# A change to a kernel

A Trainium2 kernel in raw Bass. Each change is traced through the code before it is run; then its result is given, and at the end why.

## The inputs

From the reference program:

~~~python
kernel_name = 'mk_hybrid_d2_jaxref_r8_3f3c28'
~~~

The reference program's inputs, by name, type and shape:

~~~text
L0_attn_a_x: float32 [4, 1024, 128]
L0_attn_a_W_in: float32 [128, 128]
L0_attn_a_b_in: float32 [128]
L0_attn_a_log_A: float32 [16, 8]
L0_attn_a_B_p: float32 [16, 8]
L0_attn_a_C_p: float32 [16, 8]
L0_attn_a_W_out: float32 [128, 128]
L0_attn_a_b_out: float32 [128]
L0_attn_a_gamma: float32 [128]
L0_attn_a_beta: float32 [128]
L0_attn_b_Wq: float32 [128, 128]
L0_attn_b_bq: float32 [128]
L0_attn_b_Wk: float32 [128, 128]
L0_attn_b_bk: float32 [128]
L0_attn_b_Wv: float32 [128, 128]
L0_attn_b_bv: float32 [128]
L0_ffn_gate: float32 [128, 8]
L0_ffn_experts_w1: float32 [8, 128, 512]
L0_ffn_experts_w2: float32 [8, 512, 128]
L0_ffn_experts_w3: float32 [8, 128, 512]
L1_attn_a_Wq: float32 [128, 128]
L1_attn_a_bq: float32 [128]
L1_attn_a_Wk: float32 [128, 128]
L1_attn_a_bk: float32 [128]
L1_attn_a_Wv: float32 [128, 128]
L1_attn_a_bv: float32 [128]
L1_attn_a_Wp: float32 [128, 128]
L1_attn_a_bp: float32 [128]
L1_attn_a_rel_bias_table: float32 [32, 16]
L1_attn_b_w_qkv: float32 [128, 3072]
L1_attn_b_w_out: float32 [1024, 128]
L1_attn_b_ln_g: float32 [128]
L1_attn_b_ln_b: float32 [128]
L1_attn_b_mem_beta: float32 [1, 16, 1, 1]
L1_ffn_w_router: float32 [128, 4]
L1_ffn_w_v: float32 [4, 128, 1024]
L1_ffn_w_proj: float32 [4, 512, 128]
~~~

## The kernel

This version passes the check below. Parts that the changes do not touch are left out, as marked.

~~~python
from contextlib import ExitStack
import concourse.bass as bass
from concourse import mybir
F32 = mybir.dt.float32
U32 = mybir.dt.uint32
I32 = mybir.dt.int32
ALU = mybir.AluOpType
ACT = mybir.ActivationFunctionType
AX_X = mybir.AxisListType.X
P = 128
BATCH, SEQ = 4, 1024
NT = BATCH * SEQ // P
# ... lines 13 to 19 left out
    def sb(self, name, shape, dt=F32):
        return self.ctx.enter_context(self.nc.sbuf_tensor(f"{self.prefix}_{name}", shape, dt))
    def ps(self, name, shape, dt=F32):
# ... lines 23 to 45 left out
def bl(ap, n):
    return ap.unsqueeze(2).to_broadcast([ap.shape[0], ap.shape[1], n])
# ... lines 48 to 51 left out
class Norm:
# ... lines 53 to 60 left out
    def dve_rstd(self, dve):
        dve.wait_ge(self.std_ready, 1)
        self.nc.vector.reciprocal(self.RS[:], self.std[:]).then_inc(self.rs_ready, 1)
        dve.wait_ge(self.rs_ready, 1)
    def dve_rows(self, c):
        for k in range(CT):
            n = c * CT + k
            last = self.nc.vector.tensor_scalar(self.xn[:, k, :], tile_of(self.g.X, n),
                                                tile_of(self.g.MV, n)[:, 0:1], self.RS[:, bass.ds(n, 1)],
                                                ALU.subtract, ALU.mult)
# ... lines 71 to 73 left out
        last = nc.vector.bn_stats(raw[:, k, :], tile_of(g.X, c * CT + k))
    ch.link(last)
    for k in range(CT):
        last = nc.vector.bn_aggr(g.mv4[:, k, :], raw[:, k, :])
    ch.link(last)
    return nc.vector.tensor_copy(g.MV[:, bass.ds(c * CT, CT), :], g.mv4[:])
def ssm_layer(nc, g, x, w_in_t, b_in, log_a, b_p, c_p, w_out_t, b_out, gamma, beta):
    with ExitStack() as ctx:
# ... lines 82 to 101 left out
        made, params_turned, params_ready, e_ready, setup = (s.sem(n) for n in ("made", "params_turned", "params_ready", "e_ready", "setup"))
# ... lines 103 to 110 left out
        with nc.Block() as block:
# ... lines 112 to 211 left out
            def _(pe):
# ... lines 213 to 224 left out
                def output_bias(c):
                    if c >= 2:
                        pe.wait_ge(z_ready, c - 1)
                    nc.tensor.matmul(ps_o[c % 2][:], g.ones[0:1, :], bc(brow[:], CT),
                                     start=True, stop=False, skip_group_check=True)
                def output(c):
                    pe.wait_ge(y_ready, c + 1)
                    for k in range(CT):
                        last = nc.tensor.matmul(ps_o[c % 2][:, k, :], y[:, c % 2, k * P:k * P + P], woc[:], start=False, stop=True,
                                                skip_group_check=True)
# ... lines 235 to 256 left out
            def _(dve):
# ... lines 258 to 266 left out
                def input_scale(k):
                    lo, hi = GROUPS[k][0] * CT, GROUPS[k][1] * CT
                    dve.wait_ge(std_in, k + 1)
                    nc.vector.reciprocal(RS[:, lo:hi], std[:, lo:hi]).then_inc(rs_in, 1)
                    dve.wait_ge(rs_in, k + 1)
                    nc.vector.scalar_tensor_tensor(NB[:, lo:hi], g.MV[:, lo:hi, 0], -1.0, RS[:, lo:hi], ALU.mult, ALU.mult).then_inc(nb_in, 1)
                def constants():
# ... lines 274 to 277 left out
                    nc.vector.reciprocal(cols[:, 4:5], cols[:, 7:8]).then_inc(setup, 1)
# ... lines 279 to 300 left out
                def output_scale(c):
# ... lines 302 to 304 left out
                    nc.vector.reciprocal(ro[:, c % 2, :], so[:, c % 2, :]).then_inc(ro_ready, 1)
# ... lines 306 to 351 left out
def expert_layer(nc, g, name, experts, top, weights, gate_w, up_of, down, result=None):
# ... lines 353 to 356 left out
    SLOTS = K + E - 1
# ... lines 358 to 362 left out
    with ExitStack() as ctx:
# ... lines 364 to 389 left out
        held, past_mid, tok, second, spare = (s.sb(n, [P, SLOTS]) for n in ("held", "past_mid", "tok", "second", "spare"))
# ... lines 391 to 401 left out
        ps = s.ps("ps", [P, 8, 512])
# ... lines 403 to 405 left out
        names = ("std_ready", "made", "steps_made", "later_ready", "ids_ready", "chain", "xn_ready", "xn_stored", "xn_turned", "xt_ready",
                 "gate_ready", "lg_ready", "lg_copied", "lg_turned", "hots_ready", "ranks_ready", "gap_ready", "ex_ready", "tiles_ready", "signs_ready", "halves_ready", "coded_ready", "summed", "sums_ready", "codes_ready", "experts_ready", "table_ready", "place_ready",
                 "up_copied", "x_turned", "xst_ready", "g_ready", "u_ready", "silu_ready", "hid_ready", "y_ready", "y_copied",
                 "first_added", "pool_first", "weighted", "x_ready", "x_added")
        S = {n: s.sem(n) for n in names}
# ... lines 411 to 422 left out
        with nc.Block() as block:
            @block.sync
            def _(sp):
# ... lines 426 to 435 left out
                if result is not None:
                    for c in range(NC_):
                        if pool_adds(c):
                            sp.wait_ge(S["x_ready"], c + 1 if top == 2 else c // 2 + 1)
# ... lines 440 to 444 left out
            def _(pool):
# ... lines 446 to 469 left out
                pool.sem_inc(S["made"], 1)
# ... lines 471 to 488 left out
                for c in range(NC_):
                    if pool_adds(c):
# ... lines 491 to 500 left out
                        nc.gpsimd.tensor_tensor(xc, xc, got[:, top - 1, c * CT:c * CT + CT, :], ALU.add).then_inc(S["x_ready"], 1)
            @block.scalar
            def _(act):
# ... lines 504 to 536 left out
                def up_weights(n):
                    e = nc.values_load(table_e[0:1, n:n + 1], engines=(mybir.EngineType.Activation,), min_val=0, max_val=E - 1,
                                       skip_runtime_bounds_check_because="table_e counts the experts that end before a slot and is cut at E - 1 by VectorE")
                    if n >= WS:
                        act.wait_ge(S["u_ready"], n - WS + 1)
# ... lines 542 to 560 left out
            def _(pe):
# ... lines 562 to 612 left out
                def up(n, first, bank):
                    for j in range(IB):
                        last = nc.tensor.matmul(ps[:, bank, j * P:j * P + P], up_w[:, n % WS, first + j * P:first + j * P + P], xst[:, n % 2, :], start=True, stop=True)
# ... lines 616 to 627 left out
                for n in range(SLOTS):
# ... lines 629 to 635 left out
                    up(n, CHUNK, 2 + n % 2).then_inc(S["u_ready"], 1)
# ... lines 637 to 644 left out
            def _(dve):
                ch = Chain(dve, S["chain"])
                dve.wait_ge(S["std_ready"], 1)
                ch.link(nc.vector.reciprocal(rstd[:], std[:]))
                for c in range(NC_):
                    for t in range(c * CT, c * CT + CT):
                        last = nc.vector.tensor_scalar(xn[:, t, :], g.X[:, t, :], g.MV[:, t, 0:1], rstd[:, t:t + 1], ALU.subtract, ALU.mult)
# ... lines 652 to 656 left out
                for b in range(2):
                    dve.wait_ge(S["lg_turned"], b + 1)
                    half = slice(b * (NT // 2), b * (NT // 2) + NT // 2)
                    for r in range(top):
                        here = lg[:, half] if r else ps_l[:, half]
                        if r:
                            ch.link(nc.vector.scalar_tensor_tensor(lg[:, half], hot[:, 0, half], -3.0e38, ps_l[:, half], ALU.mult, ALU.add))
                        ch.link(nc.vector.tensor_reduce(best[:, r, half], here, AX_X, ALU.max))
                        ch.link(nc.vector.tensor_tensor(is_best[:, half], here, bl(best[:, r, half], E), ALU.is_equal))
                        ch.link(nc.vector.tensor_tensor(is_best[:, half], is_best[:, half], bc(countdown[:], NT // 2), ALU.mult))
                        ch.link(nc.vector.tensor_reduce(first[:, half], is_best[:, half], AX_X, ALU.max))
                        ch.link(nc.vector.tensor_tensor(hot[:, r, half], bc(countdown[:], NT // 2), bl(first[:, half], E), ALU.is_equal))
                if top == 2:
                    nc.vector.tensor_tensor(hots[:], hot[:, 0], hot[:, 1], ALU.add).then_inc(S["hots_ready"], 1)
                    nc.vector.tensor_tensor(wsum[:], best[:, 1], best[:, 0], ALU.subtract).then_inc(S["gap_ready"], 1)
# ... lines 672 to 679 left out
                ch.link(nc.vector.tensor_scalar(tiles[:], tiles[:], HALF, None, ALU.subtract))
                ch.link(nc.vector.tensor_tensor_scan(done[:], g.ones[:, 0:E], tiles[:], 0.0, ALU.mult, ALU.add))
                nc.vector.tensor_tensor(rank[:], upto[:], ps_rank, ALU.add)
                ch.link(nc.vector.scalar_tensor_tensor(start[:], done[:], -63.5 / P, tiles[:], ALU.add, ALU.subtract))
                ch.link(nc.vector.scalar_tensor_tensor(rank[:], bl(start[:], NT), float(P), rank[:], ALU.mult, ALU.add))
# ... lines 685 to 689 left out
                ch.link(nc.vector.tensor_scalar(tile_no[:], tile_no[:], HALF, None, ALU.subtract))
# ... lines 691 to 694 left out
                for k in range(K):
                    times = code_twice if by_vector(k) else code
                    nc.vector.tensor_scalar(coded[:, k, :], slot_hf[:], tile_all[:, k:k + 1], times[:, k % NT:k % NT + 1], ALU.is_equal, ALU.mult).then_inc(S["coded_ready"], 1)
                    if by_vector(k):
                        nc.vector.tensor_scalar(signs[:, k, :], col_id[:], rows_of[:, k:k + 1], 0.5, ALU.is_lt, ALU.subtract).then_inc(S["halves_ready"], 1)
                ch.link(nc.vector.tensor_tensor(past[:], bl(slot_id[0:1, :], E), bc(done[0:1], SLOTS), ALU.is_ge))
# ... lines 701 to 711 left out
                ch.link(nc.vector.scalar_tensor_tensor(tok[:], held[:], float(MID), past_mid[:], ALU.add, ALU.add))
                nc.vector.tensor_copy(token_at[:], tok[:]).then_inc(S["table_ready"], 1)
                ch.link(nc.vector.scalar_tensor_tensor(spare[:], held[:], 0.0, spare_row[:], ALU.is_equal, ALU.mult))
                if top == 2:
                    ch.link(nc.vector.tensor_scalar(second[:], codes[:, 1], 0.0, float(TOKENS), ALU.not_equal, ALU.mult))
                    ch.link(nc.vector.tensor_tensor(tok[:], tok[:], second[:], ALU.add))
                nc.vector.tensor_tensor(result_at[:], tok[:], spare[:], ALU.add).then_inc(S["place_ready"], 1)
                if top == 2:
                    dve.wait_ge(S["ex_ready"], 1)
                    ch.link(nc.vector.tensor_scalar_add(wsum[:], ex[:], 1.0))
                    ch.link(nc.vector.reciprocal(w_all[:, 0, :], wsum[:]))
                    ch.link(nc.vector.tensor_tensor(w_all[:, 1, :], w_all[:, 0, :], ex[:], ALU.mult))
                def hidden(n):
                    dve.wait_ge(S["silu_ready"], n + 1)
                    dve.wait_ge(S["u_ready"], n + 1)
# ... lines 727 to 750 left out
                def measure(c):
                    if pool_adds(c):
                        dve.wait_ge(S["x_ready"], c + 1 if top == 2 else c // 2 + 1)
# ... lines 754 to 768 left out
def landmark_layer(nc, g, wq, bq, wk, bk, wv, bv):
# ... lines 770 to 775 left out
    with ExitStack() as ctx:
# ... lines 777 to 792 left out
        loaded, made, spread = (s.sem(n) for n in ("loaded", "made", "spread"))
# ... lines 794 to 802 left out
        with nc.Block() as block:
# ... lines 804 to 809 left out
            def _(pool):
# ... lines 811 to 819 left out
                def row(n):
# ... lines 821 to 823 left out
                    last = nc.gpsimd.tensor_scalar(xn[:, c % 4, k, :], g.X[:, n, :], g.MV[:, n, 0:1], RS[:, n:n + 1], ALU.subtract, ALU.mult)
# ... lines 825 to 864 left out
            def _(pe):
# ... lines 866 to 879 left out
                def sum_tile(n):
                    b, t = n // TB, n % TB
                    bank = ps_sum[:, b % 2, :]
# ... lines 883 to 886 left out
                    nc.tensor.matmul(bank[:, 0:P], kk[:, n % 4, :], k3[:, n % 4, :], start=(t == 0), stop=(t == TB - 1), skip_group_check=True)
                    nc.tensor.matmul(bank[0:LM, P:2 * P], avg[:, WIN - PER * t:WIN - PER * t + LM], kk[:, n % 4, :],
                                     start=False, stop=(t == TB - 1), skip_group_check=True)
# ... lines 890 to 943 left out
            def _(dve):
                dve.wait_ge(std_ready, 1)
                nc.vector.reciprocal(RS[:], std[:]).then_inc(rstd_ready, 1)
                dve.wait_ge(rstd_ready, 1)
                for c in range(AHEAD):
                    for k in range(CT):
                        n = c * CT + k
                        last = nc.vector.tensor_scalar(xn[:, c, k, :], g.X[:, n, :], g.MV[:, n, 0:1], RS[:, n:n + 1], ALU.subtract, ALU.mult)
# ... lines 952 to 963 left out
                def weigh(n):
                    dve.wait_ge(exp_ready, n + 1)
                    nc.vector.reciprocal(rs[:, n, :], sums[:, n, :]).then_inc(rs_ready, 1)
# ... lines 967 to 1017 left out
def causal_layer(nc, g, wq, bq, wk, bk, wv, bv, wp, bp, table, wq_sw, bq_sw, wk_sw, bk_sw, rope, onehot):
    H, D = 16, 8
    TB = SEQ // P
    NP = 3
    KD = NP * NP * D
# ... lines 1023 to 1025 left out
    U = BATCH * NG
    SCALE = 1.0 / D ** 0.5
# ... lines 1028 to 1046 left out
    def halves_of(b):
        return [slice(0, CHUNK), slice(CHUNK, SEQ)] if b == 0 else [slice(0, SEQ)]
# ... lines 1049 to 1052 left out
    def walk(turn_x=idle, project=idle, split=idle, values=idle, turn_bias=idle, stack=idle, top=idle, join=idle, lower=idle,
# ... lines 1054 to 1088 left out
        for u in range(U):
            b, gr = u // NG, u % NG
            for bi in range(NB):
# ... lines 1092 to 1117 left out
                if b + 1 < BATCH:
# ... lines 1119 to 1133 left out
        turn_y(BATCH - 1, n + 1)
        out(BATCH - 1, n + 2)
    with ExitStack() as ctx:
# ... lines 1137 to 1153 left out
        vp = s.sb("vp", [P, 2, TB, H, D + 1])
# ... lines 1155 to 1167 left out
        ps = s.ps("ps", [P, 8, 512])
        dram_bias = nc.dram_tensor("scratch_bias", (H, 384), F32).ap()
        dram_toeplitz = nc.dram_tensor("scratch_toeplitz", (H, P, W2), F32).ap()
        dram_pieces = [nc.dram_tensor("scratch_q_piece", (2, NP, D, H, SEQ), BF).ap(), nc.dram_tensor("scratch_k_piece", (2, D, NP, H, SEQ), BF).ap()]
# ... lines 1172 to 1200 left out
        with nc.Block() as block:
            @block.sync
            def _(sp):
# ... lines 1204 to 1223 left out
                def stack(u):
# ... lines 1225 to 1229 left out
                    heads = slice(gr * G4, gr * G4 + G4)
                    q_rows = dram_pieces[0][b % 2].rearrange("a d h t -> (a d) h t")[:, heads]
                    k_rows = dram_pieces[1][b % 2].rearrange("d c h t -> (d c) h t")[:, heads]
                    sp.dma_start(stacks[0:KD, u % 3, 0], q_rows.unsqueeze(1).to_broadcast([NP * D, NP, G4, SEQ])).then_inc(stacks_loaded[u % 3], 16)
                    for a in range(NP):
                        sp.dma_start(stacks[a * NP * D:(a + 1) * NP * D, u % 3, 1], k_rows).then_inc(stacks_loaded[u % 3], 16)
# ... lines 1236 to 1248 left out
            def _(pool):
# ... lines 1250 to 1257 left out
                nc.gpsimd.memset(vp[:, :, :, :, D:D + 1], 1.0).then_inc(filled, 1)
# ... lines 1259 to 1262 left out
                def split(b, side):
# ... lines 1264 to 1273 left out
                    nc.gpsimd.tensor_tensor(full[:], full[:], piece[:, 0, :], ALU.subtract).then_inc(rest1, 1)
# ... lines 1275 to 1277 left out
                    nc.gpsimd.tensor_tensor(piece[:, 2, :], full[:], piece[:, 1, :], ALU.subtract).then_inc(piece3, 1)
                for b in range(BATCH):
                    if b:
                        pool.wait_ge(xt_ready, b)
                        for k in range(TB):
                            t = b * TB + k
                            last = nc.gpsimd.tensor_scalar(xn[:, k, :], g.X[:, t, :], g.MV[:, t, 0:1], norm_rs[:, t:t + 1], ALU.subtract, ALU.mult)
# ... lines 1285 to 1292 left out
            def _(act):
                nc.scalar.activation(norm_std[:], g.MV[:, :, 1], ACT.Sqrt, bias=g.eps[:, 0:1]).then_inc(std_ready, 1)
                def turn_bias(gr, n):
                    heads = slice(gr * G4 // 2, gr * G4 // 2 + G4 // 2)
# ... lines 1297 to 1319 left out
                def values(b, n):
                    act.wait_ge(slot_filled, n + 1)
                    nc.scalar.activation(vp[:, b % 2, :, :, 0:D], slot(n).rearrange("p a (t h d) -> p (a t) h d", t=CT, d=D), ACT.Copy).then_inc(vp_ready, 1)
# ... lines 1323 to 1351 left out
            def _(pe):
# ... lines 1353 to 1409 left out
                def scores(u, bi, j0):
# ... lines 1411 to 1419 left out
                    for j in range(j0, j0 + 2):
# ... lines 1421 to 1423 left out
                        last = nc.tensor.matmul(ps[:, tile_bank(i), lo - c0:hi - c0], stacks[:, u % 3, 1, j, kt * P:kt * P + P], stacks[:, u % 3, 0, j, lo:hi],
                                                start=True, stop=(lo == mid or by_vector(bi, j)), skip_group_check=True)
                        if lo < mid and not by_vector(bi, j):
                            for k in range(NP):
                                last = nc.tensor.matmul(ps[:, tile_bank(i), lo - c0:mid - c0], ident_bf[:], bias_kp[:, k, (u % NG * G4 + j) // 2, lo - kt * P:mid - kt * P],
                                                        start=False, stop=(k == NP - 1), skip_group_check=True)
                        last.then_inc(st_ready, 1)
                def products(u, bi):
# ... lines 1432 to 1440 left out
                    for j in range(G4):
                        i = u * NS + bi * G4 + j
                        pe.wait_ge(p_ready, i + 1)
                        nc.tensor.matmul(ps[32 * j:32 * j + D + 1, 7, lo - c0:hi - c0], vp[:, b % 2, kt, gr * G4 + j, :], pt[:, i % 8, lo - c0:hi - c0],
                                         start=(kt == 0), stop=(kt == 4 * q4 + 3), skip_group_check=True).then_inc(pv_done, 1)
# ... lines 1446 to 1468 left out
            def _(dve):
# ... lines 1470 to 1472 left out
                nc.vector.reciprocal(norm_rs[:], norm_std[:]).then_inc(rs_ready, 1)
                dve.wait_ge(rs_ready, 1)
                def turn_x(b, n):
                    if b == 0:
                        for t in range(TB):
                            last = nc.vector.tensor_scalar(xn[:, t, :], g.X[:, t, :], g.MV[:, t, 0:1], norm_rs[:, t:t + 1], ALU.subtract, ALU.mult)
# ... lines 1479 to 1506 left out
                def split(b, side, part):
                    if b:
                        return
                    for h, cols in enumerate(halves_of(b)):
                        if part == 1:
                            dve.wait_ge(piece1, pieces_made(b, side, h))
                            nc.vector.tensor_tensor(full[:, cols], full[:, cols], piece[:, 0, cols], ALU.subtract).then_inc(rest1, 1)
                        if part == 3:
                            dve.wait_ge(piece2, pieces_made(b, side, h))
                            dve.wait_ge(rest1, pieces_made(b, side, h))
                            nc.vector.tensor_tensor(piece[:, 2, cols], full[:, cols], piece[:, 1, cols], ALU.subtract).then_inc(piece3, 1)
# ... lines 1518 to 1521 left out
                def turn_bias(gr, n):
                    heads = slice(gr * G4 // 2, gr * G4 // 2 + G4 // 2)
                    turned = slot_row(n).rearrange("p (h r w) -> p r h w", r=2, w=W2)
                    dve.wait_ge(bias_copied, 2 * gr + 2)
                    nc.vector.tensor_tensor(bias_rest[:, gr], turned[:, 0], bias_kp[:, 0, heads], ALU.subtract).then_inc(bias_rest1, 1)
# ... lines 1527 to 1529 left out
                    nc.vector.tensor_tensor(bias_kp[:, 2, heads], bias_rest[:, gr], bias_kp[:, 1, heads], ALU.subtract).then_inc(bias_split, 1)
# ... lines 1531 to 1560 left out
                def lower(u, n):
# ... lines 1562 to 1566 left out
                    ch.mark(nc.vector.scalar_tensor_tensor(m_rest[:], turned, -1.0, m_piece[:, 0, :], ALU.mult, ALU.subtract))
# ... lines 1568 to 1570 left out
                    nc.vector.tensor_tensor(m_piece[:, 2, :], m_rest[:], m_piece[:, 1, :], ALU.subtract).then_inc(mp_ready, 1)
                def gather_y(u, n):
# ... lines 1573 to 1577 left out
                    ch.link(nc.vector.reciprocal(yrs[:], turned[:, :, :, D]))
                    nc.vector.tensor_tensor(yy[:, :, gr * G4 * D:gr * G4 * D + G4 * D].rearrange("p t (j d) -> p t j d", d=D),
                                            turned[:, :, :, 0:D], yrs[:].unsqueeze(3).to_broadcast([P, TB, G4, D]), ALU.mult).then_inc(yy_ready, 1)
                    dve.wait_ge(yy_ready, u + 1)
                    dve.sem_inc(slot_free[n % 2], 1)
                def out(b, n):
                    dve.wait_ge(slot_filled, n + 1)
                    dve.wait_ge(x_biased, b + 1)
                    xb = g.X[:, b * TB:b * TB + TB, :]
                    nc.vector.tensor_tensor(xb, slot_row(n).rearrange("p (t d) -> p t d", t=TB), xb, ALU.add).then_inc(x_added, 1)
                    dve.wait_ge(x_added, b + 1)
                    dve.sem_inc(slot_free[n % 2], 1)
                    if b == BATCH - 1:
                        for k in range(TB + 1):
                            row_stats(b, k)
                def row_stats(b, k):
                    if k < TB:
                        nc.vector.bn_stats(raw[:, k, :], g.X[:, b * TB + k, :]).then_inc(stats_made, 1)
                    if 1 <= k <= TB:
                        dve.wait_ge(stats_made, b * TB + k)
                        nc.vector.bn_aggr(g.MV[:, b * TB + k - 1, :], raw[:, k - 1, :])
                walk(turn_x=turn_x, project=project, split=split, top=top, values=values, turn_bias=turn_bias, join=join, lower=lower, scores=scores, gather_y=gather_y, out=out, row_stats=row_stats)
        s.clear()
def memory_layer(nc, g, wq, wk, wv, w_out, ln_g, ln_b, mem_beta, rope):
    H, D, SEG = 16, 64, 32
    W = SEQ // SEG
    QH = 4
    NQ = H // QH
# ... lines 1606 to 1612 stand in the diff
    GROUP = 4 * NQ
    with ExitStack() as ctx:
        s = Scope(nc, ctx, "im")
        norm = Norm(nc, g, s)
        w2 = s.sb("w2", [P, 2, H // 2, P])
        wv_s = s.sb("wv", [P, H * D])
        wo = s.sb("wo", [P, H // 2, P])
        lncol = s.sb("lncol", [P, 2])
        cs = s.sb("cs", [P, 2, SEG])
        mask = s.sb("mask", [P, PB, SEG])
        gate = s.sb("gate", [P, 3, H])
        xn = s.sb("xn2", [P, 2, CT, P])
        XT = s.sb("xt_all", [P, W, BATCH * SEG])
        ee, rr, below = s.sb("ee", [P, 4 * P]), s.sb("rr", [P, 4 * P]), s.sb("below", [P, 4 * P])
        t1, t2, mates = s.sb("t1", [P, 4 * P]), s.sb("t2", [P, 2, 4 * P]), s.sb("mates", [P, 2, 4 * P])
# ... lines 1628 to 1633 stand in the diff
        s1 = s.sb("s1", [P, QH, SEG])
        pe_, pn, pt = s.sb("pe_", [P, QH, SEG]), s.sb("pn", [P, QH, SEG]), s.sb("pt", [P, QH, SEG])
        pt_e = s.sb("pt_e", [P, 2, QH, BATCH, SEG])
        own, share, own_g = s.sb("own", [P, BATCH, SEG]), s.sb("share", [P, H]), s.sb("own_g", [P, NQ, QH, BATCH, SEG])
        nm, sm, rs = s.sb("nm", [P, QH]), s.sb("sm", [P, 2, QH]), s.sb("rs", [P, QH])
        m1 = s.sb("m1", [P, 2, QH, D])
        oT = s.sb("ot", [P, 2, H // 2, BATCH, 4, SEG])
        raw = s.sb("raw", [P, BATCH, 6])
        ps = s.ps("ps", [P, 8, 512])
        b_qk, b_lift = ps[:, 2, :], ps[:, 3, :]
        b_up = ps[:, UP:UP + BATCH, 0:PB * E1]
        b_ot = ps[:, UP:UP + PB, OT:OT + P]
        b_out = ps[:, UP + 2:UP + 4, OT:OT + 2 * P].rearrange("p c (d f) -> p c d f", f=P)
# ... lines 1647 to 1655 stand in the diff
            return ap.rearrange("p (e k) d -> p e k d", e=2)
        def over(ap, n):
# ... lines 1658 to 1664 stand in the diff
        parts = [(i, PB * q) for i in range(W // 4) for q in range(NQ)]
        products, added_in, stats_in = {}, {}, {}
        for p, (i, first) in enumerate(parts):
            for b in range(BATCH):
                slot = GROUP * (i + 1) + 4 + (2 * first + b) // (1 if i < W // 4 - 2 else 2)
                if i == W // 4 - 1:
                    slot = N + 1 + first // PB
                products.setdefault(slot, []).append((p, b))
            added_in[slot + 1] = p
            if p % NQ == NQ - 1 and i < W // 4 - 1:
                for b in range(BATCH):
                    stats_in[slot + 2 + b] = (i, b)
        adds_by = [sum(at <= k for at in added_in) for k in range(N + 7)]
        def idle(*_):
            pass
        with nc.Block() as block:
            @block.sync
            def _(sp):
                sp.dma_start(lncol[:, 0:1], ln_g.rearrange("(p a) -> p a", a=1)).then_inc(S["rows_loaded"], 16)
                sp.dma_start(lncol[:, 1:2], ln_b.rearrange("(p a) -> p a", a=1)).then_inc(S["rows_loaded"], 16)
                sp.dma_start(gate[:, 0, :], mem_beta.rearrange("a h b c -> (a h b c)").partition_broadcast(P)).then_inc(S["gate_loaded"], 16)
                for i, m in enumerate((wq, wk)):
                    sp.dma_start(w2[:, i], m.rearrange("d (n f) -> d n f", f=P)).then_inc(S["loaded"], 16)
                sp.dma_start(cs[:], rope).then_inc(S["loaded"], 16)
                sp.dma_start(wv_s[:], wv).then_inc(S["loaded"], 16)
                sp.dma_start(wo[:], w_out.rearrange("(n f) d -> f n d", f=P)).then_inc(S["loaded"], 16)
                for k in range(N):
                    sp.wait_ge(S["t2_ready"], k + 1)
                    if k >= 2:
# ... lines 1694 to 1699 stand in the diff
                for b in range(BATCH):
                    pool.wait_ge(S["made"], b + 1)
                    nc.gpsimd.affine_select(out=mask[32 * b:32 * b + 32], in_=mask[32 * b:32 * b + 32], compare_op=ALU.is_ge, fill=-1.0e30,
                                            base=0, pattern=[[0, PB], [-1, SEG]], channel_multiplier=1).then_inc(S["made"], 1)
                pool.wait_ge(S["made"], 5)
                nc.gpsimd.memset(mem[:], 0.0).then_inc(S["made"], 1)
                pool.wait_ge(S["made"], 6)
                nc.gpsimd.memset(mem[:, :, :, :, D:E1], 1.0e-6).then_inc(S["made"], 1)
                pool.wait_ge(S["made"], 7)
                nc.gpsimd.memset(uu[:, :, :, D:E1], -1.0).then_inc(S["made"], 1)
                pool.wait_ge(S["made"], 8)
                nc.gpsimd.memset(own[:], 0.0).then_inc(S["made"], 1)
                for b in range(BATCH):
# ... lines 1713 to 1718 stand in the diff
                        shape = [P, PB, BATCH, SEG]
                        gated = nc.gpsimd.tensor_tensor(own_g[:, q, e * PB:e * PB + PB], own[:].unsqueeze(1).to_broadcast(shape),
                                                        share[:, q * QH + e:q * QH + QH:2].unsqueeze(2).unsqueeze(3).to_broadcast(shape), ALU.mult)
                gated.then_inc(S["own_gated"], 1)
                pool.wait_ge(S["own_gated"], 1)
                def spread(j):
                    pool.wait_ge(S["pt_ready"], j + 1)
                    if j >= 2:
                        pool.wait_ge(S["weighed"], j - 1)
                    shape = [P, QH, BATCH, SEG]
                    nc.gpsimd.tensor_tensor(pt_e[:, j % 2], pt[:].unsqueeze(2).to_broadcast(shape), own_g[:, j % NQ], ALU.mult).then_inc(S["pte_ready"], 1)
# ... lines 1730 to 1737 stand in the diff
                    pool.wait_ge(S["ab_used"], k + 1)
                    pool.wait_ge(mates_ready[k % 2], 32 * (k // 2 + 1))
                    nc.gpsimd.tensor_tensor(rope_qk[:, k % 2].rearrange("p a b -> p (a b)"), t1[:], mates[:, k % 2, :], ALU.subtract).then_inc(S["rope_ready"], 1)
                def features(k):
                    pool.wait_ge(S["below_exp"], k + 1)
                    if k >= 3:
                        pool.wait_ge(S["recalled"], k - 2)
                    nc.gpsimd.tensor_tensor(el[:, k % 3].rearrange("p a b -> p (a b)"), ee[:], rr[:], ALU.add).then_inc(S["el_ready"], 1)
                for k in range(N + 3):
                    if k < N:
                        features(k)
                    if 0 <= k - 3 < N:
                        spread(k - 3)
                    if 0 <= k - 3 < LEARNED:
                        surprise(k - 3)
                    if k < N:
                        rotate(k)
            @block.scalar
            def _(act):
                norm.act_std(act)
                act.wait_ge(S["rows_loaded"], 32)
                for c in range(2 * BATCH):
                    b, h = c // 2, c % 2
                    act.wait_ge(S["turned"], c + 1)
                    nc.scalar.activation(XT[:, h * 16:h * 16 + 16, b * SEG:b * SEG + SEG], ps[:, 2 + c % 2, :].rearrange("p (w t) -> p w t", t=SEG), ACT.Identity,
                                         scale=lncol[:, 0:1], bias=lncol[:, 1:2]).then_inc(S["xt_ready"], 1)
                act.wait_ge(S["gate_loaded"], 16)
                nc.scalar.activation(gate[:, 1, :], gate[:, 0, :], ACT.Exp, scale=-1.0)
                nc.scalar.activation(gate[:, 2, :], gate[:, 0, :], ACT.Exp).then_inc(S["g_ready"], 1)
                def copy_out(j):
                    act.wait_ge(S["weighed"], j + 1)
                    w, q = j // NQ, j % NQ
                    if j >= 2 * GROUP and j % GROUP == 0:
                        act.wait_ge(S["out_ready"], 4 * NQ * (j // GROUP - 1))
                    nc.scalar.activation(oT[:, w // 4 % 2, q * PB:q * PB + PB, :, w % 4, :], b_ot.rearrange("p n (b t) -> p n b t", t=SEG), ACT.Copy).then_inc(S["ot_copied"], 1)
# ... lines 1773 to 1780 left out
                def recall(j):
# ... lines 1782 to 1784 left out
                    for h in range(QH):
                        last = nc.scalar.activation(pe_[:, h, :], s1[:, h, :], ACT.Exp, bias=nm[:, h:h + 1], accum_out=sm[:, j % 2, h:h + 1])
                    last.then_inc(S["p_ready"], 1)
                def lift_out(k):
                    act.wait_ge(S["lift_ready"], k + 1)
                    if k >= NQ:
                        act.wait_ge(S["weighed"], k - NQ + 1)
                    nc.scalar.activation(lift[:, k % NQ].rearrange("p a b -> p (a b)"), b_lift, ACT.Copy).then_inc(S["lifted"], 1)
                for k in range(-1, N + 5):
                    if 0 <= k - 4 < N:
                        copy_out(k - 4)
                    if 0 <= k < N:
                        lift_out(k)
                    if k + 1 < N:
                        features(k + 1)
                    if 0 <= k - 2 < N:
                        recall(k - 2)
            @block.tensor
            def _(pe):
                def for_heads(fn):
                    for blk in range(PB):
                        for b in range(BATCH):
# ... lines 1807 to 1812 stand in the diff
                    if j:
                        pe.wait_ge(S["m1_ready"], j)
                    for_heads(lambda half, bank, blk, b, tok: nc.tensor.matmul(ps[tok, bank, SC + blk * SEG:SC + blk * SEG + SEG], rope_qk[half, r, blk, tok], rope_qk[half, r, PB + blk, tok],
                                                                               start=True, stop=True, skip_group_check=True)).then_inc(S["scored"], 1)
                def weigh(j):
                    pe.wait_ge(S["m1_ready"], j + 1)
                    if LEARNED:
                        pe.wait_ge(S["mem_ready"], min(j + 1, LEARNED))
                    if j:
                        pe.wait_ge(S["ot_copied"], j)
                    pe.wait_ge(S["pte_ready"], j + 1)
                    for n in range(PB):
                        nc.tensor.matmul(ps[:, UP + n, OT:OT + P], m1[:, j % 2, 2 * n:2 * n + 2, :].rearrange("p h d -> p (h d)"), g.ident[:], start=True, stop=False, skip_group_check=True)
                    for n in range(PB):
                        for e in range(2):
                            last = nc.tensor.matmul(ps[D * e:D * e + D, UP + n, OT:OT + P], values_of(j)[:, 2 * n + e, :], pt_e[:, j % 2, PB * e + n].rearrange("p b t -> p (b t)"),
                                                    start=False, stop=True, skip_group_check=True)
                    last.then_inc(S["weighed"], 1)
# ... lines 1831 to 1843 stand in the diff
                        pe.wait_ge(S["lifted"], k)
                    nc.tensor.matmul(b_lift[:, 0:QH * D], XT[:, k // NQ, :], wv_s[:, q * QH * D:(q + 1) * QH * D], start=True, stop=True)
                def project(k):
                    q = k % NQ
                    if k:
                        pe.wait_ge(S["ab_used"], k)
                        pe.wait_ge(S["er_ready"], k)
                    x = XT[:, k // NQ, :]
                    for i in range(2):
                        for n in range(PB):
                            c = (i * PB + n) * P
                            last = nc.tensor.matmul(b_qk[:, c:c + P], w2[:, i, q * PB + n, :], x, start=True, stop=True)
                    last.then_inc(S["proj_ready"], 1)
                def product(k, p, b):
                    i, first = parts[p]
                    pe.wait_ge(S["ot_copied"], GROUP * i + 3 * NQ + first // PB + 1)
                    pe.wait_ge(S["mem_ready"], min(k - 3, LEARNED))
                    if p:
                        pe.wait_ge(S["x_ready"], p)
                    for f in range(first, first + PB):
                        last = nc.tensor.matmul(b_out[:, b // 2, b % 2, :], oT[:, i % 2, f, b].rearrange("p s t -> p (s t)"), wo[:, f, :], start=(f == first), stop=(f == first + PB - 1))
                    last.then_inc(S["out_ready"], 1)
                def learn(j):
                    r = j % 2
                    pe.wait_ge(S["u_ready"], j + 1)
                    pe.wait_ge(S["lifted"], j + 1)
                    if j:
                        pe.wait_ge(S["mem_ready"], j)
                        pe.wait_ge(S["ot_copied"], j)
                    if adds_by[j + 3]:
                        pe.wait_ge(S["x_ready"], adds_by[j + 3])
                    keys = lift[:, j % NQ, 1].rearrange("p (n f) -> p n f", f=P)
                    for blk in range(PB):
                        for parity in range(2):
# ... lines 1878 to 1884 stand in the diff
                    pe.wait_ge(S["el_ready"], k + 1)
# ... lines 1886 to 1892 stand in the diff
                        pe.wait_ge(S["xt_ready"], c - 1)
                    for n in range(CT):
                        last = nc.tensor.transpose(ps[:, 2 + c % 2, n * P:n * P + P], xn[:, c % 2, n, :], g.ident[:])
                    last.then_inc(S["turned"], 1)
                pe.wait_ge(S["xt_ready"], 2 * BATCH)
                pe.wait_ge(S["loaded"], 80)
                for k in range(-1, N + 5):
                    if 0 <= k - 2 < N:
                        score(k - 2)
                        prev(k - 2)
                    if 0 <= k < N:
                        lift_values(k)
                    if 0 <= k - 4 < N:
                        weigh(k - 4)
                    if 0 <= k - 2 < N:
                        num(k - 2)
                    if 0 <= k < N:
                        lift_keys(k)
                    if k + 1 < N:
                        project(k + 1)
                    for p, b in products.get(k, ()):
                        product(k, p, b)
                    if 0 <= k - 3 < LEARNED:
                        learn(k - 3)
            @block.vector
            def _(dve):
                norm.dve_rstd(dve)
                for c in range(2 * BATCH):
                    if c >= 2:
                        dve.wait_ge(S["turned"], c - 1)
                    for n in range(CT):
                        t = c * CT + n
# ... lines 1925 to 1931 stand in the diff
                dve.wait_ge(S["loaded"], 80)
                seg = lambda ap: ap.rearrange("p (n t) -> p n t", t=SEG)
                tab = lambda i: bc(cs[:, i, :], 4 * P // SEG)
                def remember(j):
                    dve.wait_ge(S["upd_ready"], j + 1)
                    m = mem[:, j % NQ].rearrange("p b k e -> p b (k e)")
                    nc.vector.tensor_tensor(m, m, b_up, ALU.subtract).then_inc(S["mem_ready"], 1)
                def sines(k):
                    dve.wait_ge(S["er_ready"], k + 1)
                    if k >= 2:
                        dve.wait_ge(mates_ready[k % 2], 32 * (k // 2))
                    nc.vector.tensor_tensor(seg(t2[:, k % 2, :]), seg(b_qk), tab(1), ALU.mult).then_inc(S["t2_ready"], 1)
                def cosines(k):
                    if k:
                        dve.wait_ge(S["rope_ready"], k)
                    nc.vector.tensor_tensor(seg(t1[:]), seg(b_qk), tab(0), ALU.mult).then_inc(S["ab_used"], 1)
                def shares(j):
                    dve.wait_ge(S["p_ready"], j + 1)
                    nc.vector.reciprocal(rs[:], sm[:, j % 2]).then_inc(S["rsum_ready"], 1)
                def scale_p(j):
                    dve.wait_ge(S["rsum_ready"], j + 1)
                    nc.vector.tensor_tensor(pn[:], pe_[:], bl(rs[:], SEG), ALU.mult).then_inc(S["pn_ready"], 1)
                def turn_p(j):
                    dve.wait_ge(S["pn_ready"], j + 1)
                    if j:
                        dve.wait_ge(S["pte_ready"], j)
                    nc.vector.transpose(pt[:].rearrange("p a b -> p (a b)"), pn[:].rearrange("p a b -> p (a b)")).then_inc(S["pt_ready"], 1)
                def recall(j):
                    q, r = j % NQ, j % 2
# ... lines 1961 to 1981 stand in the diff
                    if p:
                        dve.wait_ge(S["x_ready"], p)
                    rows = g.X[:, tile:NT:SEQ // P, :].rearrange("p (c d) f -> p c d f", c=2)
                    nc.vector.tensor_tensor(rows, rows, b_out, ALU.add).then_inc(S["x_ready"], 1)
                def row_stats(i, b):
                    dve.wait_ge(S["x_ready"], NQ * (i + 1))
                    nc.vector.bn_stats(raw[:, b, :], g.X[:, i + b * (SEQ // P), :]).then_inc(S["stats"], 1)
                def row_sums(i, b):
                    dve.wait_ge(S["stats"], BATCH * i + b + 1)
                    nc.vector.bn_aggr(g.MV[:, i + b * (SEQ // P), :], raw[:, b, :])
                for k in range(N + 6):
                    if 0 <= k - 4 < LEARNED:
                        remember(k - 4)
                    if k < N:
                        sines(k)
                    if k < N:
                        cosines(k)
                    if 0 <= k - 3 < N:
                        shares(k - 3)
                    if 0 <= k - 3 < N:
                        scale_p(k - 3)
# ... lines 2003 to 2009 left out
                    if 0 <= k - 2 < N:
                        recall(k - 2)
                for b in range(BATCH):
                    row_stats(W // 4 - 1, b)
                for b in range(BATCH):
# ... lines 2015 to 2018 left out
def build(nc, a, out):
    with ExitStack() as ctx:
# ... lines 2021 to 2027 left out
        E0, E1 = a["L0_ffn_gate"].shape[1], a["L1_ffn_w_router"].shape[1]
# ... lines 2029 to 2031 left out
        gate = s0.sb("gate", [P, E0])
        g.weights_loaded = s.sem("weights_loaded")
        def load_weights(sp):
            for dst, src in ((gate[:], a["L0_ffn_gate"]), (w13[:, :, 0:512], a["L0_ffn_experts_w1"].rearrange("e h i -> h e i")),
# ... lines 2036 to 2040 left out
        def place_later_weights():
            s1 = Scope(nc, later_weights, "w1")
            wv, wp, router = (s1.sb(n, sh) for n, sh in (("wv", [P, E1, 1024]), ("wproj", [P, E1, 4, P]), ("router", [P, E1])))
# ... lines 2044 to 2050 left out
        def l0_experts(name):
            expert_layer(nc, g, name, E0, 2, 16 * 4, gate, lambda e: tile_of(w13, e), lambda e, j: tile_of(w2[:, :, j, :], e))
        def l1_experts(name, result=None):
            wv, wp, router = later["wv"], later["wp"], later["router"]
            expert_layer(nc, g, name, E1, 1, 16 * 7, router, lambda e: tile_of(wv, e), lambda e, j: tile_of(wp[:, :, j, :], e), result)
# ... lines 2056 to 2071 left out
def shape_constants():
    import math
    import numpy as np
    T, D = 1024, 8
    inv = (1.0 / 10000.0 ** (np.arange(0, D, 2, dtype=np.float32) / D)).astype(np.float32)
# ... lines 2077 to 2124 left out
~~~

## The check

Each version is built for the chip and then run in the instruction-level simulator with its race detector on. The run must end, and the outputs must be finite and agree with the reference within bounds. A version can fail by a data race, a semaphore race, a deadlock, NaN or inf, wrong values, a read of memory that it has not written, or a refusal by the build. The simulator fills memory that was never written with NaN and refuses most reads of bytes that still belong to an earlier tile. The race detector takes semaphore waits and drains, with what follows from them, as order. Queue order serves between TensorE's matmuls and transposes, except in the row-tile case below; on another engine it does not order a compute instruction's write after an earlier compute instruction's read, whatever the distance. It also counts as data races, when nothing orders them, two engines on one PSUM bank and 32-partition quadrant, reads included; two matmuls from different row tiles of one tiling mode into one bank and quadrant; and two Pool instructions in which different Q7 cores both read or both write the same 16 partitions, the cores being counted from each operand's start partition. A wait on an engine's compute instruction covers its earlier compute instructions. Most reads of SBUF or PSUM bytes last written under another tensor's name are refused, padding included.

## Change 1, to the kernel above

~~~diff
--- before.py
+++ after.py
@@ -1606,7 +1606,7 @@
     PB = QH // 2
     SCALE = D ** -0.5
     E1 = D + 1
-    PR, NU, SC = 0, PB * E1, 2 * PB * E1
+    SC = 2 * PB * E1
     UP, OT = 4, 192
     N = W * NQ
     LEARNED = N - NQ
@@ -1628,6 +1628,7 @@
         rope_qk = s.sb("rope_qk", [P, 2, 2 * PB, P])
         el = s.sb("el", [P, 3, 2 * PB, P])
         mem = s.sb("mem", [P, NQ, BATCH, PB, E1])
+        mem_by = s.sb("mem_by", [P, NQ, 2, BATCH, PB, E1])
         lift = s.sb("lift", [P, NQ, 2, QH * D])
         uu = s.sb("uu", [P, 2, QH, E1])
         rd, dn = s.sb("rd", [P, QH]), s.sb("dn", [P, QH])
@@ -1647,9 +1648,10 @@
         names = ("rows_loaded", "gate_loaded", "loaded", "made", "g_ready", "setup", "xn_ready", "turned", "xt_ready", "proj_ready", "t2_ready", "mates_even", "mates_odd",
                  "ab_used", "below_ready", "er_ready", "below_exp", "el_ready", "rope_ready", "lift_ready", "lifted", "scored", "recalled", "s1_ready", "rd_ready", "nm_ready",
                  "known", "u_ready", "den_ready", "dn_ready", "m1_ready", "p_ready", "share_ready", "own_gated", "rsum_ready", "pn_ready", "pt_ready", "pte_ready",
-                 "upd_ready", "mem_ready", "weighed", "ot_copied", "out_ready", "x_ready", "stats")
+                 "upd_ready", "mem_ready", "placed_a", "placed_b", "placed_c", "placed_d", "weighed", "ot_copied", "out_ready", "x_ready", "stats")
         S = {n: s.sem(n) for n in names}
         mates_ready = (S["mates_even"], S["mates_odd"])
+        placed = (S["placed_a"], S["placed_b"], S["placed_c"], S["placed_d"])
         def both_banks(first, width):
             return ps[:, 0:2, first:first + width]
         def pairs(ap):
@@ -1658,7 +1660,7 @@
             return ap.rearrange("p (e k) -> p e k", e=2).unsqueeze(3).to_broadcast([P, 2, PB, n])
         def sorted_heads(ap):
             return ap.rearrange("p (k e) d -> p e k d", e=2)
-        prev_view, num_view = (both_banks(c, PB * E1).rearrange("p e (k d) -> p e k d", k=PB) for c in (PR, NU))
+        prev_view, num_view = (ps[:, bank, 0:QH * E1].rearrange("p (h d) -> p h d", d=E1) for bank in range(2))
         score_view = both_banks(SC, PB * SEG)
         def values_of(j):
             return lift[:, j % NQ, 0].rearrange("p (h d) -> p h d", h=QH)
@@ -1694,6 +1696,12 @@
                         sp.wait_ge(S["rope_ready"], k - 1)
                     for odd in range(2):
                         sp.dma_start(mates[1 - odd:P:2, k % 2, :], t2[odd:P:2, k % 2, :]).then_inc(mates_ready[k % 2], 16)
+                    if 0 <= k - 4 < N - NQ:
+                        j = k - 4
+                        sp.wait_ge(S["mem_ready"], j + 1)
+                        for e in range(2):
+                            half = slice(D * e, D * e + D)
+                            sp.dma_start(mem_by[half, j % NQ, e], mem[half, j % NQ]).then_inc(placed[j % NQ], 16)
             @block.gpsimd
             def _(pool):
                 nc.gpsimd.memset(mask[:], 0.0).then_inc(S["made"], 1)
@@ -1713,6 +1721,11 @@
                     pool.wait_ge(S["made"], 9 + b)
                     nc.gpsimd.memset(own[SEG * b:SEG * b + SEG, b, :], 1.0).then_inc(S["made"], 1)
                 pool.wait_ge(S["made"], 13)
+                nc.gpsimd.memset(mem_by[:], 0.0).then_inc(S["made"], 1)
+                pool.wait_ge(S["made"], 14)
+                for e in range(2):
+                    nc.gpsimd.memset(mem_by[D * e:D * e + D, :, e, :, :, D:E1], 1.0e-6).then_inc(S["made"], 1)
+                pool.wait_ge(S["made"], 16)
                 pool.wait_ge(S["share_ready"], 1)
                 for q in range(NQ):
                     for e in range(2):
@@ -1730,8 +1743,8 @@
                 def surprise(j):
                     pool.wait_ge(S["known"], j + 1)
                     pool.wait_ge(S["lifted"], j + 1)
-                    new = pairs(uu[:, j % 2, :, 0:D])
-                    nc.gpsimd.tensor_tensor(new, new, sorted_heads(values_of(j)), ALU.subtract).then_inc(S["u_ready"], 1)
+                    new = uu[:, j % 2, :, 0:D]
+                    nc.gpsimd.tensor_tensor(new, new, values_of(j), ALU.subtract).then_inc(S["u_ready"], 1)
                 def rotate(k):
                     if k >= 2:
                         pool.wait_ge(S["scored"], k - 1)
@@ -1807,6 +1820,11 @@
                             for parity in range(2):
                                 last = fn(slice(D * parity, D * parity + D), parity, blk, b, slice(SEG * b, SEG * b + SEG))
                     return last
+                def for_pairs(fn):
+                    for blk in range(PB):
+                        for b in range(BATCH):
+                            last = fn(blk, b, slice(SEG * b, SEG * b + SEG))
+                    return last
                 def score(j):
                     r = j % 2
                     pe.wait_ge(S["rope_ready"], j + 1)
@@ -1831,13 +1849,13 @@
                 def prev(j):
                     q, r = j % NQ, j % 3
                     if j >= NQ:
-                        pe.wait_ge(S["mem_ready"], j - NQ + 1)
-                    for_heads(lambda half, bank, blk, b, tok: nc.tensor.matmul(ps[tok, bank, PR + blk * E1:PR + blk * E1 + E1], el[half, r, PB + blk, tok], mem[half, q, b, blk, :],
-                                                                               start=True, stop=True, skip_group_check=True))
+                        pe.wait_ge(placed[q], 32 * (j // NQ))
+                    for_pairs(lambda blk, b, tok: nc.tensor.matmul(ps[tok, 0, blk * 2 * E1:blk * 2 * E1 + 2 * E1], el[:, r, PB + blk, tok], mem_by[:, q, :, b, blk, :],
+                                                                   start=True, stop=True, skip_group_check=True))
                 def num(j):
                     q, r = j % NQ, j % 3
-                    for_heads(lambda half, bank, blk, b, tok: nc.tensor.matmul(ps[tok, bank, NU + blk * E1:NU + blk * E1 + E1], el[half, r, blk, tok], mem[half, q, b, blk, :],
-                                                                               start=True, stop=True, skip_group_check=True)).then_inc(S["recalled"], 1)
+                    for_pairs(lambda blk, b, tok: nc.tensor.matmul(ps[tok, 1, blk * 2 * E1:blk * 2 * E1 + 2 * E1], el[:, r, blk, tok], mem_by[:, q, :, b, blk, :],
+                                                                   start=True, stop=True, skip_group_check=True)).then_inc(S["recalled"], 1)
                 def lift_values(k):
                     q = k % NQ
                     if k:
@@ -1878,7 +1896,7 @@
                             half = slice(D * parity, D * parity + D)
                             for b in range(BATCH):
                                 tok = slice(SEG * b, SEG * b + SEG)
-                                last = nc.tensor.matmul(b_up[half, b, blk * E1:blk * E1 + E1], keys[tok, blk, half], uu[tok, r, PB * parity + blk, :],
+                                last = nc.tensor.matmul(b_up[half, b, blk * E1:blk * E1 + E1], keys[tok, blk, half], uu[tok, r, 2 * blk + parity, :],
                                                         start=True, stop=True, skip_group_check=True)
                     last.then_inc(S["upd_ready"], 1)
                 def lift_keys(k):
@@ -1886,7 +1904,7 @@
                     for n in range(PB):
                         last = nc.tensor.transpose(b_lift[:, QH * D + n * P:QH * D + n * P + P], el[:, k % 3, PB + n, :], g.ident[:])
                     last.then_inc(S["lift_ready"], 1)
-                pe.wait_ge(S["made"], 13)
+                pe.wait_ge(S["made"], 16)
                 for c in range(2 * BATCH):
                     pe.wait_ge(S["xn_ready"], c + 1)
                     if c >= 2:
@@ -1925,7 +1943,7 @@
                         last = nc.vector.tensor_scalar(xn[:, c % 2, n, :], g.X[:, t, :], g.MV[:, t, 0:1], norm.RS[:, t:t + 1], ALU.subtract, ALU.mult)
                     last.then_inc(S["xn_ready"], 1)
                 dve.wait_ge(S["g_ready"], 1)
-                dve.wait_ge(S["made"], 13)
+                dve.wait_ge(S["made"], 16)
                 nc.vector.tensor_scalar_add(gate[:, 1:3, :], gate[:, 1:3, :], 1.0).then_inc(S["setup"], 1)
                 dve.wait_ge(S["setup"], 1)
                 nc.vector.reciprocal(share[:], gate[:, 2, :]).then_inc(S["share_ready"], 1)
@@ -1961,21 +1979,20 @@
                     dve.wait_ge(S["recalled"], j + 1)
                     nc.vector.scalar_tensor_tensor(s1[:].rearrange("p (e k) t -> p e (k t)", e=2), score_view, SCALE, bc(mask[:].rearrange("p k t -> p (k t)"), 2),
                                                    ALU.mult, ALU.add).then_inc(S["s1_ready"], 1)
-                    nc.vector.reciprocal(rd[:].rearrange("p (e k) -> p e k", e=2), prev_view[:, :, :, D]).then_inc(S["rd_ready"], 1)
+                    nc.vector.reciprocal(rd[:], prev_view[:, :, D]).then_inc(S["rd_ready"], 1)
                     dve.wait_ge(S["s1_ready"], j + 1)
                     nc.vector.tensor_reduce(nm[:], s1[:], AX_X, ALU.max, negate=True).then_inc(S["nm_ready"], 1)
                     dve.wait_ge(S["rd_ready"], j + 1)
-                    nc.vector.scalar_tensor_tensor(dn[:].rearrange("p (e k) -> p e k", e=2), num_view[:, :, :, D], 1.0e-6,
-                                                   gate[:, 1, q * QH:q * QH + QH].rearrange("p (k e) -> p e k", e=2), ALU.add, ALU.mult).then_inc(S["den_ready"], 1)
+                    nc.vector.scalar_tensor_tensor(dn[:], num_view[:, :, D], 1.0e-6, gate[:, 1, q * QH:q * QH + QH], ALU.add, ALU.mult).then_inc(S["den_ready"], 1)
                     if 2 <= j < LEARNED:
                         dve.wait_ge(S["upd_ready"], j - 1)
-                    nc.vector.tensor_tensor(pairs(uu[:, r, :, 0:D]), prev_view[:, :, :, 0:D], over(rd[:], D), ALU.mult).then_inc(S["known"], 1)
+                    nc.vector.tensor_tensor(uu[:, r, :, 0:D], prev_view[:, :, 0:D], bl(rd[:], D), ALU.mult).then_inc(S["known"], 1)
                     dve.wait_ge(S["den_ready"], j + 1)
                     nc.vector.reciprocal(dn[:], dn[:]).then_inc(S["dn_ready"], 1)
                     dve.wait_ge(S["dn_ready"], j + 1)
                     if j >= 2:
                         dve.wait_ge(S["weighed"], j - 1)
-                    nc.vector.tensor_tensor(sorted_heads(m1[:, r]), num_view[:, :, :, 0:D], over(dn[:], D), ALU.mult).then_inc(S["m1_ready"], 1)
+                    nc.vector.tensor_tensor(m1[:, r], num_view[:, :, 0:D], bl(dn[:], D), ALU.mult).then_inc(S["m1_ready"], 1)
                 def add(p):
                     tile = parts[p][0]
                     dve.wait_ge(S["out_ready"], BATCH * (p + 1))
~~~

### Trace

**Step 1. Hunks in order.** Sizes: H=16, D=64, SEG=32, W=32, QH=4, NQ=4, PB=2, E1=65, N=128, LEARNED=124.
1. `PR`, `NU` go; `SC` stays 2·2·65 = 260.
2. New SBUF `mem_by` [128,4,2,4,2,65] f32, 16640 bytes per partition.
3. Four semaphores `placed_a..d`, tuple `placed`.
4. `prev_view`, `num_view` become bank 0 and bank 1, columns 0..259, as [P,4,65].
5. SP: two DMAs mem→`mem_by` per j, after `mem_ready`.
6. Pool: three memsets of `mem_by`, `made` rises to 16.
7. `surprise` in natural head order.
8. `for_pairs`; `prev` and `num` use K=128, 130 columns.
9. `learn` indexes `uu` by 2·blk+parity.
10. PE and DVE wait for `made` 16.
11. `recall` on DVE in natural head order.

**Step 2. Removed names and space.** Are `PR` and `NU` still used? Their printed uses were `prev_view`, `prev` and `num`, all rewritten. The printed tensors of this layer sum to about 149 KB with `mem_by` (oT 32768, XT 16384, mem_by 16640, and so on), and `g.X` adds 16384. That is about 166 KB against roughly 208 KiB. Whether the later expert weights (`wv`, `wp`) are resident here is in left-out lines, so the full total cannot be formed.

**Step 3. Is the block layout right?** `mem[half e, q, b, blk]` holds head 2·blk+e. The DMA writes `mem_by[half, j % NQ, e]` from `mem[half, j % NQ]`, both [64,4,2,65] f32. The rows of the other half keep zero. The moving operand `mem_by[:, q, :, b, blk, :]` is [128,2,65], 130 elements, into `ps[tok, 0, blk*130 : +130]`. Column blk·130+e·65+d is (2·blk+e)·65+d, head h=2·blk+e, which is what `"p (h d) -> p h d"` reads. The contraction over 128 rows adds only zeros to the head's own 64. Partitions come from dim 0 alone in each operand. The counts match, 130 against 130, below 512.

**Step 4. Initial contents.** `mem` starts at 0 with 1.0e-6 in column D. `mem_by` is memset to 0, then `mem_by[D * e:D * e + D, :, e, :, :, D:E1]` to 1.0e-6, giving the same values in the diagonal halves. For j=0..3, `prev` takes no placed wait and reads this initial copy. PE has waited `made` 16. No byte of `mem_by` is unwritten.

**Step 5. The Pool memsets.** `made` counts: mask 1, selects 5, mem 6 and 7, uu 8, own 9, four squares 13, `mem_by` 14, two column fills 16. The full memset has core 4 on partitions 64..79, while the e=1 fill, counted from its start, has core 0 there. Consecutive Pool instructions are no barrier between cores, per the Trainium skill's "GPSIMD Engine Reference". The line `pool.wait_ge(S["made"], 14)` stands between them. The two fills touch disjoint halves. The following `own_g` writes come after wait 16, and that value needs both fills.

**Step 6. Read after the DMA write.** `prev(j)` for j≥4 waits `placed[q] >= 32 * (j // NQ)`. j=4: q=0, value 32, which is both DMAs of j=0. j=66: q=2, value 512, from j=2,6,..,62, 16 pairs. j=127: q=3, value 992, from j=3..123, 31 pairs. SP issues j=k-4 for k=4..127, so j=0..123 are all sent. Could a partial sum of two pairs meet the wait? The pair for j+4 needs `mem_ready` j+5, which needs `learn(j+4)`, then `u_ready`, `known`, `recalled`, and so `prev(j+4)`'s own wait on the earlier pair. Two pairs on one semaphore are never in flight together, and the full multiple of 16 per DMA is what the skill's "DMA: Bandwidth & Descriptors" asks for. `num(j)` stands after `prev(j)` on PE, so the same wait serves it.

**Step 7. Writes after reads.** Does the DMA for j overwrite `mem_by[q]` while `num(j)` reads? SP waits `mem_ready` j+1, from `remember(j)`, after `upd_ready`, `u_ready`, `known`, and DVE's `wait_ge(S["recalled"], j + 1)`; `num(j)` is done. Does `remember(j+4)` rewrite `mem[q]` under the DMA's read? It needs `learn(j+4)`, which follows `recalled` of j+4, posted after PE met `placed[q]` for j. The transfer has landed, so its read is over. The Pool initial write precedes the DMA through PE's `made` wait.

**Step 8. Does SP stall the mates transfers?** In trip k SP waits `t2_ready` k+1, then after the mates DMAs `mem_ready` k-3. On DVE, `remember(k-4)` stands before `sines(k)`, so `t2_ready` k+1 already implies `mem_ready` k-3. k=4: `mem_ready` 1. k=127: `mem_ready` 124, equal to LEARNED. PE trip k needs, for `prev(k-2)`, the DMA of j=k-6, issued in SP trip k-2. That rests on `sines(k-2)`, fed by `project(k-2)` in PE trip k-3, and on `learn(k-6)` in PE trip k-3. `score(k-2)`, just before `prev`, already needs the mates of SP trip k-2. Everything lies behind; no cycle.

**Step 9. PSUM banks and row tiles.** `score` writes parity 0 (rows 0..63) to bank 0 and parity 1 to bank 1, columns 260..323. `prev` now puts K=128 matmuls in bank 0, `num` in bank 1, columns 0..259. Do these collide with `score`? The rule concerns different row tiles of one tiling mode; a 128-row tile is another mode than the 64-row ones, and all `prev`/`num` tiles share one row tile. Bytes are disjoint too. Every matmul is start=True, stop=True, so cleared bits harm no open sum. Against DVE: `recall(j)` waits `recalled`, and `score(j+1)` waits `m1_ready` j+1, posted by recall's last instruction, which covers the earlier PSUM reads, before `prev(j+1)` writes.

**Step 10. Head order downstream.** `uu` = prev·`bl(rd[:], D)`, minus `values_of(j)` in (h d), and `learn` takes 2·blk+parity with `keys[tok, blk, half]`: consistent. `dn` takes gate columns q·4+h directly. `m1[:, r]` is natural, as `weigh` expects with `2 * n:2 * n + 2`. The softmax path keeps (e k) in `s1`, `pn`, `pt`, `pt_e` and is untouched. `rd`, `dn` are [P,4]; `bl` gives [P,4,64]. Each DVE instruction has one PSUM input; Pool's `surprise` touches SBUF only. The chain `rd_ready`, `den_ready`, `dn_ready` keeps its waits.

**Step 11. Weighing.** No printed line yields a fault. The riskiest new access is the DMA copy into `mem_by` beside `prev`/`num` and the in-place `remember`; `pe.wait_ge(placed[q], 32 * (j // NQ))` and SP's wait for `mem_ready` j+1 together close both directions. What stays open is the unseen SBUF total and the builder's acceptance of a 3-D moving operand against a 2-D output. The forecast is that the version passes.

Verdict before the run: it passes the check (chance of passing: 84 in 100).

### Result

The version passed the check. It also gave the right result on a Trainium2 chip.

## Why change 1 passed

A near version failed with a semaphore race:

~~~text
SemaphoreRace: SP (I-29919) increments semaphore 144:im_placed_even from 32 to 48 and is not ordered after PE (I-35014)'s wait for it >= 32, which can be met by SP (I-29905) (incremented it to 16), SP (I-29906) (incremented it to 32) and also by SP (I-29906) (incremented it to 32) and this update: on hardware the wait may pass after either.
~~~

From that version to this one:

~~~diff
--- before.py
+++ after.py
@@ -1649,8 +1649,8 @@
                  "ab_used", "below_ready", "er_ready", "below_exp", "el_ready", "rope_ready", "lift_ready", "lifted", "scored", "recalled", "s1_ready", "rd_ready", "nm_ready",
                  "known", "u_ready", "den_ready", "dn_ready", "m1_ready", "p_ready", "share_ready", "own_gated", "rsum_ready", "pn_ready", "pt_ready", "pte_ready",
-                 "upd_ready", "mem_ready", "placed_even", "placed_odd", "weighed", "ot_copied", "out_ready", "x_ready", "stats")
+                 "upd_ready", "mem_ready", "placed_a", "placed_b", "placed_c", "placed_d", "weighed", "ot_copied", "out_ready", "x_ready", "stats")
         S = {n: s.sem(n) for n in names}
         mates_ready = (S["mates_even"], S["mates_odd"])
-        placed = (S["placed_even"], S["placed_odd"])
+        placed = (S["placed_a"], S["placed_b"], S["placed_c"], S["placed_d"])
         def both_banks(first, width):
             return ps[:, 0:2, first:first + width]
@@ -1702,5 +1702,5 @@
                         for e in range(2):
                             half = slice(D * e, D * e + D)
-                            sp.dma_start(mem_by[half, j % NQ, e], mem[half, j % NQ]).then_inc(placed[j % 2], 16)
+                            sp.dma_start(mem_by[half, j % NQ, e], mem[half, j % NQ]).then_inc(placed[j % NQ], 16)
             @block.gpsimd
             def _(pool):
@@ -1850,5 +1850,5 @@
                     q, r = j % NQ, j % 3
                     if j >= NQ:
-                        pe.wait_ge(placed[j % 2], 32 * ((j - NQ) // 2 + 1))
+                        pe.wait_ge(placed[q], 32 * (j // NQ))
                     for_pairs(lambda blk, b, tok: nc.tensor.matmul(ps[tok, 0, blk * 2 * E1:blk * 2 * E1 + 2 * E1], el[:, r, PB + blk, tok], mem_by[:, q, :, b, blk, :],
                                                                    start=True, stop=True, skip_group_check=True))
~~~

The easiest break was a semaphore count that two copies could satisfy. Here each `mem` slot has its own semaphore: SP posts with `.then_inc(placed[j % NQ], 16)` and PE waits `pe.wait_ge(placed[q], 32 * (j // NQ))`. The next post on that semaphore after j's pair is that of j+4. It needs `mem_ready` j+5, hence `learn(j+4)`, which PE issues after `prev(j+4)` has passed its own wait.

The near version used `placed[j % 2]`, so j=0 and j=2 shared `placed_even`. `prev(4)` waits for 32, while the copy of j=2, in SP trip 6, needs `mem_ready` 3 and SP's waits ahead of it, `t2_ready` 7 and `rope_ready` 5. `mem_ready` 3 comes from `learn(2)` in PE trip 5, before `prev(4)` in trip 6, and the other two also rest on PE work ahead of `prev(4)`, so nothing places that copy after the wait, and SP does not wait for the increments of j=0 before it either. The message says so: I-29919 raises 32 to 48 and is not ordered after I-35014's wait for 32. I-29919 is likely the first copy of j=2. The deciding rule is behind the message: an increment that a wait does not count must be ordered after the wait or after the increments that the wait counts. The Trainium skill's "DMA: Bandwidth & Descriptors" gives the reason, since early engine completions of a second DMA can fill the count before the first has landed.

The trace in hindsight. Step 6 decided it: it asked whether a partial sum of two pairs could meet the wait, and ordered the pair of j+4 behind `prev(j+4)`. Its values recount correctly: 32 at j=4, 512 from 16 pairs at j=66, 992 from 31 pairs at j=127.

The space sum in step 2 rested on left-out lines. The result settles that doubt, and the builder's acceptance of the [128,2,65] moving operand against a 130-column output. The chip run gave the right result for the 128-row matmuls beside the 64-row `score` tiles of step 9.

To carry over. When DMA copies into rotating slots are counted on shared semaphores, check that the next increment on each semaphore is ordered after the consumer's wait for the previous ones, or after those previous increments themselves; here one semaphore per slot gave that order, and two for four slots raced.
